# A change to a kernel

A Trainium2 kernel in raw Bass. Each change is traced through the code before it is run; then its result is given, and at the end why.

## The inputs

From the reference program:

~~~python
kernel_name = 'mk_xattn_ffn_d1_seqx_r8_0f091e'
~~~

The reference program's inputs, by name, type and shape:

~~~text
x: float32 [2, 512, 128]
ctx_1024: float32 [2, 77, 128]
mask_Bx1xSxS2_ik1: int32 [2, 1, 512, 77]
L0_xattn_Wv: float32 [8, 8]
L0_xattn_Wk: float32 [8, 8]
L0_xattn_Wq: float32 [8, 8]
L0_xattn_Wo: float32 [128, 128]
L0_xattn_bo: float32 [128]
L0_ffn_router_w: float32 [8, 128]
L0_ffn_w_fc: float32 [8, 512, 128]
L0_ffn_w_proj: float32 [8, 128, 512]
L0_ffn_shared_fc: float32 [512, 128]
L0_ffn_shared_proj: float32 [128, 512]
~~~

## The kernel

This version passes the check below. Parts that the changes do not touch are left out, as marked.

~~~python
from contextlib import ExitStack
import concourse.bass as bass
from concourse import mybir
F32 = mybir.dt.float32
F32R = mybir.dt.float32r
BF16 = mybir.dt.bfloat16
I32 = mybir.dt.int32
U32 = mybir.dt.uint32
ALU = mybir.AluOpType
ACT = mybir.ActivationFunctionType
AX_X = mybir.AxisListType.X
P = 128
B, S, D = 2, 512, 128
NT = B * S // P
TB = S // P
H, HD = 16, 8
SK = 77
SKP = 80
UH = H // 2
JH = 4
NU = NT * 2
UPB = TB * 2
CH = UH * SKP // P
NE = 8
NN = NE + 1
FF = 512
FT = FF // P
TOPK = 2
TLAG = 3
PNR = 4
WARM = 9
EPS = 1e-5
MASKED = -1e20
SCALE = 1.0 / float(D) ** 0.5
SMALL = 3 * HD
NDYN = (TOPK * S) // P - 1
TPH = NE + NDYN
NTILE = B * TPH
ROW = D + 4
ID, WT = D, D + 1
SKIP = 4095
GROUP = 4
GPH = -(-TPH // GROUP)
NG = B * GPH
HSLOTS = 8
RSLOTS = 4
YSLOTS = 3 * NT
XSLOTS = 20
UPBANKS = 3
SENT_FIRST = 5
def xattn_moe(nc, x, ctx_t, mask, small, wo_r, bo, w_all, out):
    ctx = ExitStack()
    with ctx:
        def sb(name, shape, dt):
            return ctx.enter_context(nc.sbuf_tensor(name, shape, dt))
        def sem(name):
            return ctx.enter_context(nc.semaphore(name))
        slots_dram = nc.dram_tensor("slots_dram", (NTILE * P, ROW), F32).ap()
        y_dram = nc.dram_tensor("y_dram", (TOPK * B * S, D), F32).ap()
        x_area = sb("x_area", [P, 3 * NT * D], F32)
        x_sb = x_area[:, 0:NT * D].rearrange("p (t d) -> p t d", d=D)
        xn = x_area[:, NT * D:2 * NT * D].rearrange("p (t d) -> p t d", d=D)
        x_bo = x_area[:, 2 * NT * D:3 * NT * D].rearrange("p (t d) -> p t d", d=D)
        y_sb = x_area[:, :].rearrange("p (i d) -> p i d", d=D)
        ctx_sb = sb("ctx_sb", [P, B * SK], F32)
        mask_sb = sb("mask_sb", [P, NT, SK], I32)
        small_sb = sb("small_sb", [P, SMALL], F32)
        wo_sb = sb("wo_sb", [P, D + NE], F32)
# ... lines 69 to 73 left out
        minus_half = sb("minus_half", [P, TB], F32)
        stats = sb("stats", [P, 2, NT, 6], F32)
        mv = sb("mv", [P, 2, NT, 2], F32)
        var_eps = sb("var_eps", [P, 2, NT], F32)
        rstd = sb("rstd", [P, 2, NT], F32)
        xn_hi = sb("xn_hi", [P, B, S], F32R)
        xn_lo = sb("xn_lo", [P, B, S], F32R)
# ... lines 81 to 87 left out
        kq_lo = sb("kq_lo", [P, B, SK], F32R)
        mask_bias = sb("mask_bias", [P, NT, SK], BF16)
        v_area = sb("v_area", [P, XSLOTS * P], F32)
        vblk = v_area[:, 0:B * 2 * CH * P].rearrange("p (c q) -> p c q", q=P)
# ... lines 92 to 103 left out
        attn_t = sb("attn_t", [P, S], F32)
        x2 = sb("x2", [P, NT, D], F32)
        xn2_t = sb("xn2_t", [P, B, S], F32)
        rows = sb("rows", [P, NT, TOPK, ROW], F32)
        empty = sb("empty", [P, ROW], F32)
        ints = sb("ints", [P, 64], I32)
        iota_e = sb("iota_e", [P, NE], F32)
        thresholds = sb("thresholds", [P, NE - 1], F32)
        k_extra = sb("k_extra", [P, NE], F32)
        iota_tile = sb("iota_tile", [P, NDYN], F32)
        before = sb("before", [P, NE, NE], F32)
# ... lines 115 to 120 left out
        w_den = sb("w_den", [P, B, TB], F32)
        sel = sb("sel", [P, B, TOPK, TB, NE], BF16)
        sel_sum = sb("sel_sum", [P, B, NE], BF16)
        first_slot = sb("first_slot", [P, B, TOPK, TB], F32)
        over = sb("over", [P, NE, NE - 1], F32)
        extra = sb("extra", [P, B, NE], F32)
        below = sb("below", [P, NE, NE], F32)
        base_tile = sb("base_tile", [P, B, NE], F32)
        shift0 = sb("shift0", [P, NE], F32)
        moved = sb("moved", [P, TB, NE], F32)
        slot_e = sb("slot_e", [P, TB, NE], F32)
        slot_sel = sb("slot_sel", [P, TOPK, TB, NE], F32)
        slot_f = sb("slot_f", [P, TOPK, TB], F32)
        slot = sb("slot", [P, B, TOPK, TB], U32)
        tile_end = sb("tile_end", [1, NE], F32)
        tile_cmp = sb("tile_cmp", [1, NDYN, NE - 1], F32)
        tile_net = sb("tile_net", [1, B, 8], I32)
        w = sb("w", [P, NN, 2 * FF], F32)
        g_area = sb("g_area", [P, NTILE * ROW], F32)
        xg = g_area[:, :].rearrange("p (i c) -> p i c", c=ROW)
        y_in = g_area[:, 0:TOPK * NT * D].rearrange("p (k t d) -> p k t d", k=TOPK, d=D)
        hid = sb("hid", [P, HSLOTS, S], F32)
        upper_f = hid[:, 0, 0:P]
        ps = ctx.enter_context(nc.psum_tensor("ps", [P, 8, 512], F32))
        PROB_BANK = (4, 5)
        PV_BANK, MISC_BANK = 6, 7
        X_BANK = (6, 7, 4, 5)
        UP_BANK = (0, 1, 2)
        Y_BANK = (3, 4)
        XT_BANK = (5, 6)
        SHARED_BANK = (3, 5)
        x_in = [sem("x_in0"), sem("x_in1")]
        mask_in = [sem("mask_in0"), sem("mask_in1")]
        ctx_in, small_in, wo_in, bo_in = (sem(n) for n in ("ctx_in", "small_in", "wo_in", "bo_in"))
        w_in = [sem(f"w_in{n}") for n in range(NN)]
        extra_in = [sem(f"extra_in{j}") for j in range(NDYN)]
        xg_in = [sem(f"xg_in{g}") for g in range(NG)]
        y_in_done = [sem("y_in0"), sem("y_in1")]
        slots_set = sem("slots_set")
        y_out = [sem("y_out0"), sem("y_out1")]
        slots_done = [sem("slots_done0"), sem("slots_done1")]
        out_done = sem("out_done")
        pool_step, dve_step = sem("pool_step"), sem("dve_step")
        ident_ready, const_ready, bd_ready, head_ready = (sem(n) for n in (
            "ident_ready", "const_ready", "bd_ready", "head_ready"))
        bias_ready, xbo_ready, vblk_t_ready = sem("bias_ready"), sem("xbo_ready"), sem("vblk_t_ready")
        var_ready, rstd_ready, xn_ready = sem("var_ready"), sem("rstd_ready"), sem("xn_ready")
        xt_done, xn_hi_done, xn_lo_done = sem("xt_done"), sem("xn_hi_done"), sem("xn_lo_done")
        kv_done, kv_read, kq_done, kq_split, warm_ready = (sem(n) for n in (
            "kv_done", "kv_read", "kq_done", "kq_split", "warm_ready"))
        kblk_ready = [[sem(f"kblk_ready{b}{half}") for half in range(2)] for b in range(B)]
        vt_done, vblk_ready = sem("vt_done"), sem("vblk_ready")
        score_done, max_done, sub_done, exp_done, sum_done, rec_done, norm_done = (sem(n) for n in (
            "score_done", "max_done", "sub_done", "exp_done", "sum_done", "rec_done", "norm_done"))
        pt_done, pt_read, pv_half, attn_read, proj_o = (sem(n) for n in (
            "pt_done", "pt_read", "pv_half", "attn_read", "proj_o"))
        x2_done, xt2_done, xn2_read = sem("x2_done"), sem("xt2_done"), sem("xn2_read")
        empty_ready, table_ready = sem("empty_ready"), sem("table_ready")
        logit_done, gap_done, gap_exp_done, sel_done, sel_sum_done = (sem(n) for n in (
            "logit_done", "gap_done", "gap_exp_done", "sel_done", "sel_sum_done"))
        rank_done, weight_done, copy_done, slot_done, net_done = (sem(n) for n in (
            "rank_done", "weight_done", "copy_done", "slot_done", "net_done"))
        up_done, relu_done, square_done, down_done = (sem(n) for n in (
            "up_done", "relu_done", "square_done", "down_done"))
        base_done, y_read, xgt_done, xgt_read, total_done = (sem(n) for n in (
            "base_done", "y_read", "xgt_done", "xgt_read", "total_done"))
        def at_least(eng, s, n):
            if n > 0:
                eng.wait_ge(s, n)
        def heads_of(bank):
            return ps[:, bank, 0:JH * SK].rearrange("p (j k) -> p j k", k=SK)
        def key_blocks(eng, dst, src, b, half):
            heads = slice(half * UH, half * UH + UH)
            eng.wait_ge(kq_split, 2)
            eng.tensor_tensor(dst[:, b, heads, :],
                              src[:, b, :].bitcast(F32).unsqueeze(1).broadcast_to([P, UH, SK]),
                              head_mask[:, heads].unsqueeze(2).broadcast_to([P, UH, SK]), ALU.mult)\
               .then_inc(kblk_ready[b][half], 1)
        def weights_of(i):
            j = i % TPH
            return w[:, 1 + j, :] if j < NE else w_spare[:, j - NE, :]
        def tiles_of(g):
            b, q = g // GPH, g % GPH
            return range(b * TPH + q * GROUP, b * TPH + min(TPH, (q + 1) * GROUP))
        def group_of(i):
            j = i % TPH
            return i // TPH * GPH + j // GROUP, j % GROUP == 1
        def block_of(i):
            return FT + i
        LAST_BLOCKS = FT + NTILE
        def downs(u):
            if u < FT:
                return 1
            return u - FT + 2 if u < LAST_BLOCKS else NTILE + 2
        def rank_ps():
            return ps[:, MISC_BANK, 64:64 + TB * NE].rearrange("p (t e) -> p t e", e=NE)
        def count_ps():
            return ps[:, MISC_BANK, 128:128 + NE]
        def load_y(eng, y_v, k):
            eng.wait_ge(y_out[0], 16 * TPH)
            eng.wait_ge(y_out[1], 16 * TPH)
            for h in range(2):
                tiles = slice(h * TB, (h + 1) * TB)
                eng.dma_start(y_in[:, k, tiles, :], y_v[:, k, tiles, :]).then_inc(y_in_done[h], 16)
        block = ctx.enter_context(nc.Block())
        @block.sync
        def _(sp):
            x_v = x.rearrange("(t p) d -> p t d", p=P)
            sp.dma_start(x_sb[:, 0:TB, :], x_v[:, 0:TB, :]).then_inc(x_in[0], 16)
            sp.dma_start(ctx_sb[:, :], ctx_t).then_inc(ctx_in, 16)
            mask_v = mask.rearrange("(t p) k -> p t k", p=P)
            for b in range(B):
                sp.dma_start(mask_sb[:, b * TB:(b + 1) * TB, :], mask_v[:, b * TB:(b + 1) * TB, :])\
                  .then_inc(mask_in[b], 16)
            sp.dma_start(x_sb[:, TB:NT, :], x_v[:, TB:NT, :]).then_inc(x_in[1], 16)
            sp.dma_start(wo_sb[:, :], wo_r).then_inc(wo_in, 16)
            sp.dma_start(bo_sb[:, :], bo.partition_broadcast(P)).then_inc(bo_in, 16)
            sp.wait_ge(empty_ready, 1)
            sp.dma_start(slots_dram.rearrange("(i p) c -> p i c", p=P),
                         empty[:, :].unsqueeze(1).broadcast_to([P, NTILE, ROW])).then_inc(slots_set, 16)
            for n in range(NN):
                sp.dma_start(w[:, n, :], w_all[n, :, :]).then_inc(w_in[n], 16)
            slots_v = slots_dram.rearrange("(i p) c -> p i c", p=P)
            for b in range(B):
                sp.wait_ge(slots_done[b], 16 * TOPK * TB)
                for g in range(b * GPH, (b + 1) * GPH):
                    i = tiles_of(g)
                    sp.dma_start(xg[:, i[0]:i[-1] + 1, :], slots_v[:, i[0]:i[-1] + 1, :]).then_inc(xg_in[g], 16)
                sp.wait_ge(net_done, b + 1)
                sp.wait_ge(attn_read, B)
                for j in range(NDYN):
                    i = b * TPH + NE + j
                    if b > 0:
                        sp.wait_ge(down_done, downs(block_of(i - TPH)))
                    n = sp.value_load(tile_net[0:1, b, j:j + 1], min_val=0, max_val=NE - 1)
                    sp.dma_start(weights_of(i), w_all[bass.ds(n + 1, 1), :, :].rearrange("n p c -> p (n c)"))\
                      .then_inc(extra_in[j], 16)
            y_v = y_dram.rearrange("(k t p) d -> p k t d", k=TOPK, p=P)
            out_v = out.rearrange("(t p) d -> p t d", p=P)
            load_y(sp, y_v, 0)
            sp.wait_ge(total_done, 1)
            sp.dma_start(out_v[:, 0:TB, :], x2[:, 0:TB, :]).then_inc(out_done, 16)
            sp.wait_ge(out_done, 16 * 2)
        @block.gpsimd
        def _(pool):
            steps = [0]
            def link(ins):
                steps[0] += 1
                ins.then_inc(pool_step, 1)
                pool.wait_ge(pool_step, steps[0])
            link(pool.memset(head_mask[:, :], 1.0))
            link(pool.affine_select(out=head_mask[:, :], in_=head_mask[:, :], compare_op=ALU.is_ge, fill=0.0,
                                    base=0, pattern=[[-HD, H]], channel_multiplier=1))
            pool.affine_select(out=head_mask[:, :], in_=head_mask[:, :], compare_op=ALU.is_ge, fill=0.0,
                               base=HD - 1, pattern=[[HD, H]], channel_multiplier=-1).then_inc(head_ready, 1)
            link(pool.memset(ident[:, :], 0.0))
            pool.affine_select(out=ident[:, :], in_=ident[:, :], compare_op=ALU.not_equal, fill=1.0,
                               base=0, pattern=[[-1, P]], channel_multiplier=1).then_inc(ident_ready, 1)
            link(pool.memset(minus_half[:, :], -0.5))
            def root_inverse(i, which, g):
                pool.wait_ge(var_ready, i + 1)
                pool.tensor_tensor(rstd[:, which, g * TB:(g + 1) * TB], var_eps[:, which, g * TB:(g + 1) * TB],
                                   minus_half[:, :], ALU.pow).then_inc(rstd_ready, 1)
            def mask_to_bias(first, last):
                pool.wait_ge(mask_in[first // TB], 16)
                pool.tensor_scalar(mask_bias[:, first:last, :], mask_sb[:, first:last, :],
                                   0.0, MASKED, ALU.is_equal, ALU.mult).then_inc(bias_ready, 1)
            pool.wait_ge(ident_ready, 1)
            pool.tensor_copy(ident_bf[:, :], ident[:, :]).then_inc(ident_ready, 1)
            pool.memset(empty[:, :], 0.0).then_inc(pool_step, 1)
            steps[0] += 1
            pool.wait_ge(pool_step, steps[0])
            pool.memset(empty[:, ID:ID + 1].bitcast(I32), SKIP).then_inc(empty_ready, 1)
            root_inverse(0, 0, 0)
            mask_to_bias(0, 1)
# ... lines 296 to 300 left out
            def normalise(k):
                pool.wait_ge(rec_done, k + 1)
                at_least(pool, pt_done, 2 * (k - PNR + 1))
                pool.tensor_tensor(prob_n[:, k % PNR, :, 0:SK], prob[:, k % 2, :, :],
                                   s_rec[:, k % 2, :].unsqueeze(2).broadcast_to([P, UH, SK]),
                                   ALU.mult).then_inc(norm_done, 1)
            def add_bias(b):
                pool.wait_ge(bo_in, 16)
                pool.wait_ge(x_in[b], 16)
                tiles = slice(b * TB, (b + 1) * TB)
                pool.tensor_tensor(x_bo[:, tiles, :], x_sb[:, tiles, :],
                                   bo_sb[:, :].unsqueeze(1).broadcast_to([P, TB, D]), ALU.add)\
                    .then_inc(xbo_ready, 1)
            def v_blocks(b):
                pool.wait_ge(kv_read, 2)
                pool.tensor_tensor(vblk_t[:, b, :, 0:SK], v_t[:, b, :].unsqueeze(1).broadcast_to([P, H, SK]),
                                   head_mask[:, :].unsqueeze(2).broadcast_to([P, H, SK]),
                                   ALU.mult).then_inc(vblk_t_ready, 1)
            def tables():
                pool.iota(ints[:, 0:16], pattern=[[1024, TOPK], [P, NT]], base=0, channel_multiplier=1)
                pool.iota(ints[:, 16:24], pattern=[[1, NE]], base=0, channel_multiplier=0)
                pool.iota(ints[:, 24:31], pattern=[[P, NE - 1]], base=P, channel_multiplier=0)
                pool.iota(ints[:, 32:40], pattern=[[-P, NE]], base=(NE - 1) * P, channel_multiplier=0)
                link(pool.iota(ints[:, 40:40 + NDYN], pattern=[[1, NDYN]], base=0, channel_multiplier=0))
                for k in range(TOPK):
                    pool.tensor_copy(rows[:, :, k, ID:ID + 1].rearrange("p t c -> p (t c)").bitcast(I32),
                                     ints[:, NT * k:NT * (k + 1)])
                pool.tensor_copy(iota_e[:, :], ints[:, 16:24])
                pool.tensor_copy(thresholds[:, :], ints[:, 24:31])
                pool.tensor_copy(k_extra[:, :], ints[:, 32:40])
                pool.tensor_copy(iota_tile[:, :], ints[:, 40:40 + NDYN])
                pool.memset(ones[:, :], 1.0)
                pool.memset(rows[:, :, :, WT + 1:ROW], 0.0)
                pool.memset(upper_f, 1.0)
                link(pool.memset(before[:, :, :], 1.0))
                pool.affine_select(out=before[:, :, :], in_=before[:, :, :], compare_op=ALU.is_ge, fill=0.0,
                                   base=-1, pattern=[[1, NE], [-1, NE]], channel_multiplier=0)
                link(pool.affine_select(out=upper_f, in_=upper_f, compare_op=ALU.is_ge, fill=0.0,
                                        base=-1, pattern=[[1, P]], channel_multiplier=-1))
                pool.tensor_copy(upper[:, :], upper_f).then_inc(table_ready, 1)
            v_blocks(0)
            for k in range(NU):
                if k == 14:
                    root_inverse(2, 1, 0)
                normalise(k)
                if k == 4:
                    mask_to_bias(TB, NT)
                if k in (3, 8):
                    key_blocks(pool, kblk_lo, kq_lo, 1, k // 8)
                if k == 0:
                    v_blocks(1)
                if k == 6:
                    tables()
                if k == 9:
                    add_bias(0)
                if k == 12:
                    add_bias(1)
            def send_rows(b, first, last):
                pool.wait_ge(slots_set, 16)
                pool.wait_ge(weight_done, b + 1)
                pool.wait_ge(copy_done, b + 1)
                pool.wait_ge(slot_done, b + 1)
                for i in range(first, last):
                    k, t = i // TB, i % TB
                    pool.indirect_dma_start(
                        out=slots_dram, out_offset=bass.IndirectOffsetOnAxis(ap=slot[:, b, k, t:t + 1], axis=0),
                        in_=rows[:, b * TB + t, k, :], in_offset=None).then_inc(slots_done[b], 16)
            send_rows(0, 0, SENT_FIRST)
            root_inverse(3, 1, 1)
            send_rows(0, SENT_FIRST, TOPK * TB)
            send_rows(1, 0, TOPK * TB)
            for i in range(NTILE):
                pool.wait_ge(y_read, i + 1)
                pool.indirect_dma_start(
                    out=y_dram, out_offset=bass.IndirectOffsetOnAxis(ap=xg[:, i, ID:ID + 1].bitcast(U32), axis=0),
                    in_=y_sb[:, i % YSLOTS, :], in_offset=None, bounds_check=TOPK * B * S - 1, oob_is_err=False)\
                    .then_inc(y_out[i // TPH], 16)
        @block.scalar
        def _(act):
# ... lines 380 to 393 left out
            def spread_keys(dst, src, b, half):
                act.wait_ge(kq_split, 2)
                for head in range(half * UH, half * UH + UH):
                    last = act.activation(dst[:, b, head, :], src[:, b, :].bitcast(F32), ACT.Copy,
                                          scale=head_mask[:, head:head + 1])
                last.then_inc(kblk_ready[b][half], 1)
            spread_keys(kblk_hi, kq_hi, 0, 1)
            spread_keys(kblk_lo, kq_lo, 0, 1)
            def exps(k):
                act.wait_ge(sub_done, k + 1)
                at_least(act, norm_done, k - 1)
                act.activation(prob[:, k % 2, :, :], s_sub[:, k % 2, :, :], ACT.Exp, scale=SCALE)\
                    .then_inc(exp_done, 1)
            def read_transposed(k):
                b, half, qt = k // UPB, k % UPB // TB, k % TB
                if b > 0:
                    act.wait_ge(pv_half, half + 1)
                at = 0
                for i, cnt in enumerate((3, CH - 3)):
                    act.wait_ge(pt_done, 2 * k + i + 1)
                    act.activation(prob_t[:, half, at:at + cnt, qt * P:(qt + 1) * P],
                                   ps[:, PROB_BANK[i], 0:cnt * P].rearrange("p (c q) -> p c q", q=P),
                                   ACT.Copy).then_inc(pt_read, 1)
                    at += cnt
            def read_attn(b):
                act.wait_ge(pv_half, 2 * b + 2)
                if b > 0:
                    act.wait_ge(proj_o, b)
                act.activation(attn_t[:, :], ps[:, PV_BANK, :], ACT.Copy).then_inc(attn_read, 1)
            def read_xn2(b):
                act.wait_ge(xt2_done, TB * (b + 1))
                act.activation(xn2_t[:, b, :], ps[:, MISC_BANK, :], ACT.Copy).then_inc(xn2_read, 1)
            def copy_rows(b):
                tiles = slice(b * TB, (b + 1) * TB)
                act.wait_ge(xn_ready, TB * (B + b + 1))
                act.activation(rows[:, tiles, 1, 0:D], rows[:, tiles, 0, 0:D], ACT.Copy).then_inc(copy_done, 1)
            def gap_exps(b):
                act.wait_ge(gap_done, b + 1)
                act.activation(gap_exp[:, b, :], gap[:, b, :], ACT.Exp).then_inc(gap_exp_done, 1)
            for k in range(NU + TLAG):
# ... lines 434 to 449 left out
                if k == 5:
                    act.wait_ge(xt_done, NT)
                    act.activation(xn_hi[:, 1, :], ps[:, PV_BANK, :], ACT.Copy).then_inc(xn_hi_done, 1)
                if k == 16:
# ... lines 454 to 457 left out
            def relu(u):
                act.wait_ge(up_done, u + 1)
                at_least(act, square_done, u - RSLOTS + 1)
                act.activation(r[:, u % RSLOTS, :], ps[:, UP_BANK[u % UPBANKS], :], ACT.Relu).then_inc(relu_done, 1)
            def read_group(g):
                i = tiles_of(g)
                act.wait_ge(xgt_done, g + 1)
                at = i[0] % TPH
                act.activation(xg_t[:, at:at + len(i), :],
                               ps[:, XT_BANK[g % 2], 0:len(i) * P].rearrange("p (i q) -> p i q", q=P),
                               ACT.Copy).then_inc(xgt_read, 1)
            def weigh(i):
                act.wait_ge(down_done, downs(block_of(i)))
                if i == YSLOTS:
                    act.wait_ge(y_out[0], 16 * TPH)
                act.activation(y_sb[:, i % YSLOTS, :], ps[:, Y_BANK[i % 2], 0:D], ACT.Copy,
                               scale=xg[:, i, WT:WT + 1]).then_inc(y_read, 1)
            for u in range(FT):
                relu(u)
            read_xn2(1)
            copy_rows(1)
            gap_exps(1)
            read_group(0)
            for i in range(NTILE):
                relu(block_of(i))
                g, second = group_of(i)
                if second and g + 1 < NG:
                    read_group(g + 1)
                if i >= 2:
                    weigh(i - 2)
            weigh(NTILE - 2)
            weigh(NTILE - 1)
            for u in range(LAST_BLOCKS, LAST_BLOCKS + FT):
                relu(u)
            load_y(act, y_dram.rearrange("(k t p) d -> p k t d", k=TOPK, p=P), 1)
            act.wait_ge(total_done, 2)
            act.dma_start(out.rearrange("(t p) d -> p t d", p=P)[:, TB:NT, :], x2[:, TB:NT, :]).then_inc(out_done, 16)
        @block.vector
        def _(dve):
            steps = [0]
            def step(ins):
                steps[0] += 1
                ins.then_inc(dve_step, 1)
            def link(ins):
                step(ins)
                dve.wait_ge(dve_step, steps[0])
            def layer_norm_stats(which, src, g):
                for t in range(g * TB, (g + 1) * TB):
                    last = dve.bn_stats(stats[:, which, t, :], src[:, t, :])
                link(last)
                for t in range(g * TB, (g + 1) * TB):
                    last = dve.bn_aggr(mv[:, which, t, :], stats[:, which, t, :])
                link(last)
                dve.tensor_scalar(var_eps[:, which, g * TB:(g + 1) * TB], mv[:, which, g * TB:(g + 1) * TB, 1],
                                  EPS, None, ALU.add).then_inc(var_ready, 1)
            def layer_norm_apply(i, which, src, dst, g):
                dve.wait_ge(rstd_ready, i + 1)
                for t in range(g * TB, (g + 1) * TB):
                    dve.tensor_scalar(dst[:, t, :], src[:, t, :], mv[:, which, t, 0:1],
                                      rstd[:, which, t:t + 1], ALU.subtract, ALU.mult).then_inc(xn_ready, 1)
# ... lines 518 to 520 left out
            for i in range(3):
                dve.tensor_tensor(bd[:, i, :, :],
                                  small_sb[:, i * HD:(i + 1) * HD].unsqueeze(1).broadcast_to([P, H, HD]),
                                  head_mask[:, :].unsqueeze(2).broadcast_to([P, H, HD]),
                                  ALU.mult).then_inc(bd_ready, 1)
            dve.wait_ge(x_in[0], 16)
            layer_norm_stats(0, x_sb, 0)
            layer_norm_apply(0, 0, x_sb, xn, 0)
            kq = ps[:, PROB_BANK[1], 0:B * SK].rearrange("p (b k) -> p b k", k=SK)
            dve.wait_ge(kq_split, 1)
# ... lines 531 to 536 left out
            def scores_max(k):
                dve.wait_ge(score_done, k + 1)
                dve.tensor_reduce(s_max[:, k % 2, :].rearrange("p (g j) -> p g j", j=JH),
                                  ps[:, 2 * (k % 2):2 * (k % 2) + 2, 0:JH * SK]
                                  .rearrange("p g (j k) -> p g j k", k=SK), AX_X, ALU.max)\
                    .then_inc(max_done, 1)
            def scores_sub(k):
                dve.wait_ge(max_done, k + 1)
                at_least(dve, exp_done, k - 1)
                dve.tensor_tensor(s_sub[:, k % 2, :, :].rearrange("p (g j) k -> p g j k", j=JH),
                                  ps[:, 2 * (k % 2):2 * (k % 2) + 2, 0:JH * SK]
                                  .rearrange("p g (j k) -> p g j k", k=SK),
                                  s_max[:, k % 2, :].rearrange("p (g j) -> p g j", j=JH).unsqueeze(3)
                                  .broadcast_to([P, 2, JH, SK]), ALU.subtract).then_inc(sub_done, 1)
            def probs_sum(k):
                dve.wait_ge(exp_done, k + 1)
                dve.tensor_reduce(s_sum[:, k % 2, :], prob[:, k % 2, :, :], AX_X, ALU.add).then_inc(sum_done, 1)
            def probs_rec(k):
                dve.wait_ge(sum_done, k + 1)
                at_least(dve, norm_done, k - 1)
                dve.reciprocal(s_rec[:, k % 2, :], s_sum[:, k % 2, :]).then_inc(rec_done, 1)
            def residual(b):
                dve.wait_ge(proj_o, b + 1)
                dve.wait_ge(xbo_ready, b + 1)
                dve.tensor_tensor(x2[:, b * TB:(b + 1) * TB, :],
                                  ps[:, MISC_BANK, :].rearrange("p (t d) -> p t d", d=D),
                                  x_bo[:, b * TB:(b + 1) * TB, :], ALU.add).then_inc(x2_done, 1)
                dve.wait_ge(x2_done, b + 1)
            xn2 = rows[:, :, 0, 0:D]
            def route(b):
                dve.wait_ge(logit_done, b + 1)
                logits = ps[:, MISC_BANK, 0:TB * NE].rearrange("p (t e) -> p t e", e=NE)
                for t in range(TB):
                    last = dve.max(top[:, b, t, :], logits[:, t, :])
                link(last)
                for t in range(TB):
                    last = dve.max_index(top_at[:, b, t, :], top[:, b, t, :], logits[:, t, :])
                link(last)
                dve.wait_ge(table_ready, 1)
                dve.tensor_tensor(sel[:, b, :, :, :],
# ... lines 577 to 582 left out
                with nc.allow_low_precision("counts of at most eight"):
                    dve.tensor_reduce(sel_sum[:, b, :], sel[:, b, :, :, :].rearrange("p k t e -> p e k t"),
                                      mybir.AxisListType.XY, ALU.add).then_inc(sel_sum_done, 1)
                step(dve.tensor_scalar(first_slot[:, b, :, :], top_at[:, b, :, 0:TOPK].rearrange("p t k -> p k t"),
                                       float(P), float(b * TPH * P), ALU.mult, ALU.add))
            def weigh(b):
                tiles = slice(b * TB, (b + 1) * TB)
                dve.wait_ge(gap_exp_done, b + 1)
                link(dve.tensor_scalar(w_den[:, b, :], gap_exp[:, b, :], 1.0, None, ALU.add))
                link(dve.reciprocal(rows[:, tiles, 0, WT], w_den[:, b, :]))
                dve.tensor_tensor(rows[:, tiles, 1, WT], gap_exp[:, b, :], rows[:, tiles, 0, WT], ALU.mult)\
                    .then_inc(weight_done, 1)
            def over_tiles(a):
                return a.unsqueeze(1).broadcast_to([P, TB, NE])
            def assign(b):
                dve.wait_ge(rank_done, b + 1)
                link(dve.tensor_tensor(over[:, :, :], count_ps().unsqueeze(2).broadcast_to([P, NE, NE - 1]),
                                       thresholds[:, :].unsqueeze(1).broadcast_to([P, NE, NE - 1]), ALU.is_gt))
                link(dve.tensor_reduce(extra[:, b, :], over[:, :, :], AX_X, ALU.add))
                link(dve.tensor_tensor(below[:, :, :], before[:, :, :],
                                       extra[:, b, :].unsqueeze(1).broadcast_to([P, NE, NE]), ALU.mult))
                link(dve.tensor_reduce(base_tile[:, b, :], below[:, :, :], AX_X, ALU.add))
                link(dve.scalar_tensor_tensor(shift0[:, :], base_tile[:, b, :], float(P), k_extra[:, :],
                                              ALU.mult, ALU.add))
                link(dve.scalar_tensor_tensor(moved[:, :, :], rank_ps(), float(P), over_tiles(shift0[:, :]),
                                              ALU.is_ge, ALU.mult))
                link(dve.tensor_tensor(slot_e[:, :, :], moved[:, :, :], rank_ps(), ALU.add))
                link(dve.tensor_tensor(slot_sel[:, :, :, :], sel[:, b, :, :, :],
                                       slot_e[:, :, :].unsqueeze(1).broadcast_to([P, TOPK, TB, NE]), ALU.mult))
                link(dve.tensor_reduce(slot_f[:, :, :], slot_sel[:, :, :, :], AX_X, ALU.add))
                dve.tensor_tensor(slot[:, b, :, :], slot_f[:, :, :], first_slot[:, b, :, :], ALU.add)\
                    .then_inc(slot_done, 1)
            def nets(b):
                link(dve.tensor_tensor(tile_end[:, :], base_tile[0:1, b, :], extra[0:1, b, :], ALU.add))
                link(dve.tensor_tensor(tile_cmp[:, :, :],
                                       tile_end[:, 0:NE - 1].unsqueeze(1).broadcast_to([1, NDYN, NE - 1]),
                                       iota_tile[0:1, :].unsqueeze(2).broadcast_to([1, NDYN, NE - 1]), ALU.is_le))
                with nc.allow_low_precision("whole numbers below eight"):
                    dve.tensor_reduce(tile_net[:, b, 0:NDYN], tile_cmp[:, :, :], AX_X, ALU.add).then_inc(net_done, 1)
            for k in range(NU + 1):
                if k == 0:
                    dve.wait_ge(x_in[1], 16)
                    layer_norm_stats(0, x_sb, 1)
                if k < NU:
                    scores_max(k)
# ... lines 628 to 633 left out
                if k == 2:
                    layer_norm_apply(1, 0, x_sb, xn, 1)
                if k == 6:
                    dve.wait_ge(xn_hi_done, TB + 1)
                    dve.tensor_tensor(xn_lo[:, 1, :], ps[:, PV_BANK, :], xn_hi[:, 1, :].bitcast(F32),
                                      ALU.subtract).then_inc(xn_lo_done, 1)
                if k == 14:
                    residual(0)
                    layer_norm_stats(1, x2, 0)
                if k == 15:
                    layer_norm_apply(2, 1, x2, xn2, 0)
            route(0)
            weigh(0)
            assign(0)
            nets(0)
            residual(1)
            layer_norm_stats(1, x2, 1)
            def square(u):
                dve.wait_ge(relu_done, u + 1)
                if u >= HSLOTS:
                    dve.wait_ge(down_done, downs(u - HSLOTS))
                dve.tensor_tensor(hid[:, u % HSLOTS, :], r[:, u % RSLOTS, :], r[:, u % RSLOTS, :], ALU.mult)\
                    .then_inc(square_done, 1)
            def add_shared(b):
                tiles = slice(b * TB, (b + 1) * TB)
                dve.wait_ge(down_done, 1 if b == 0 else NTILE + 2)
                dve.tensor_tensor(x2[:, tiles, :], ps[:, SHARED_BANK[b], :].rearrange("p (t d) -> p t d", d=D),
                                  x2[:, tiles, :], ALU.add).then_inc(base_done, 1)
            square(0)
            layer_norm_apply(3, 1, x2, xn2, 1)
            for u in range(1, FT):
                square(u)
            route(1)
            weigh(1)
            add_shared(0)
            assign(1)
            nets(1)
            for u in range(FT, LAST_BLOCKS + FT):
                square(u)
            add_shared(1)
            for h in range(2):
                tiles = slice(h * TB, (h + 1) * TB)
                dve.wait_ge(y_in_done[h], 16 * TOPK)
                link(dve.tensor_tensor(x2[:, tiles, :], x2[:, tiles, :], y_in[:, 0, tiles, :], ALU.add))
                dve.tensor_tensor(x2[:, tiles, :], x2[:, tiles, :], y_in[:, 1, tiles, :], ALU.add)\
                    .then_inc(total_done, 1)
        @block.tensor
        def _(pe):
            def three(out_ap, w_h, w_l, m, m_l, start, stop):
                pe.matmul(out_ap, lhsT=w_h, rhs=m, start=start, stop=False)
                pe.matmul(out_ap, lhsT=w_h, rhs=m_l, start=False, stop=False)
                return pe.matmul(out_ap, lhsT=w_l, rhs=m, start=False, stop=stop)
            pe.wait_ge(warm_ready, 1)
            def keep_warm(count):
                for _ in range(count):
                    pe.matmul(ps[:, 3, :], lhsT=warm[:, 0:P], rhs=warm[:, :], start=True, stop=True)
            keep_warm(WARM)
            pe.wait_ge(bd_ready, 3)
            pe.wait_ge(ctx_in, 16)
            def bd_of(i):
                return bd[:, i, :, :].rearrange("p h e -> p (h e)")
            pe.matmul(ps[:, PROB_BANK[0], 0:B * SK], lhsT=bd_of(0), rhs=ctx_sb[:, :], start=True, stop=True)
            pe.matmul(ps[:, PROB_BANK[0], 256:256 + B * SK], lhsT=bd_of(2), rhs=ctx_sb[:, :],
                      start=True, stop=True).then_inc(kv_done, 1)
# ... lines 698 to 700 left out
            def transpose_x(i, src, g, bank, done):
                for t in range(TB):
                    pe.wait_ge(xn_ready, TB * i + t + 1)
                    pe.transpose(ps[:, bank, t * P:(t + 1) * P], src[:, g * TB + t, :], ident[:, :])\
                        .then_inc(done, 1)
# ... lines 706 to 716 left out
            def scores(k):
# ... lines 718 to 729 left out
                for i in range(2):
                    g = 2 * half + i
                    dst = heads_of(2 * (k % 2) + i)
                    q = slice(qt * P, (qt + 1) * P)
                    pe.matmul(dst, lhsT=ident_bf[:, :],
                              rhs=mask_bias[:, b * TB + qt, :].unsqueeze(1).broadcast_to([P, JH, SK]),
                              start=True, stop=False)
                    heads = slice(g * JH, (g + 1) * JH)
                    last = three(dst, xn_hi[:, b, q], xn_lo[:, b, q],
                                 kblk_hi[:, b, heads, :], kblk_lo[:, b, heads, :], False, True)
                last.then_inc(score_done, 1)
            def transpose_probs(k):
                pe.wait_ge(norm_done, k + 1)
                pe.wait_ge(const_ready, 2)
                at_least(pe, pt_read, 2 * k)
                rows_n = prob_n[:, k % PNR, :, :].rearrange("p h k -> p (h k)")
                for c in range(CH):
                    i, at = (0, c) if c < 3 else (1, c - 3)
                    ins = pe.transpose(ps[:, PROB_BANK[i], at * P:(at + 1) * P],
                                       rows_n[:, c * P:(c + 1) * P], ident[:, :])
                    if c in (2, CH - 1):
                        ins.then_inc(pt_done, 1)
            def pv(b, c):
                half = c // CH
                if c % CH == 0:
                    pe.wait_ge(pt_read, 2 * (UPB * b + TB * (half + 1)))
                    if b > 0 and c == 0:
                        pe.wait_ge(attn_read, b)
                pe.wait_ge(vblk_ready, (b * 2 * CH + c) // 4 + 1)
                ins = pe.matmul(ps[:, PV_BANK, :], lhsT=vblk[:, b * 2 * CH + c, :],
                                rhs=prob_t[:, half, c % CH, :], start=(c == 0), stop=(c == 2 * CH - 1))
                if c % CH == CH - 1:
                    ins.then_inc(pv_half, 1)
            def project_out(b):
                pe.wait_ge(attn_read, b + 1)
                if b == 0:
                    pe.wait_ge(wo_in, 16)
                    pe.wait_ge(vblk_ready, 5)
                else:
                    pe.wait_ge(slot_done, b)
                for t in range(TB):
                    last = pe.matmul(ps[:, MISC_BANK, t * P:(t + 1) * P], lhsT=attn_t[:, t * P:(t + 1) * P],
                                     rhs=wo_sb[:, 0:D], start=True, stop=True)
                last.then_inc(proj_o, 1)
            xn2 = rows[:, :, 0, 0:D]
            def logits(b):
                pe.wait_ge(xn2_read, b + 1)
                for t in range(TB):
                    last = pe.matmul(ps[:, MISC_BANK, t * NE:(t + 1) * NE],
                                     lhsT=xn2_t[:, b, t * P:(t + 1) * P],
                                     rhs=wo_sb[:, D:D + NE], start=True, stop=True)
                last.then_inc(logit_done, 1)
# ... lines 782 to 833 left out
            def first_shared(b):
                return 0 if b == 0 else LAST_BLOCKS
            def up_shared(b):
                pe.wait_ge(xn2_read, b + 1)
                for f in range(FT):
                    u = first_shared(b) + f
                    if u == 0:
                        pe.wait_ge(sub_done, NU)
                        pe.wait_ge(w_in[0], 16)
                    at_least(pe, relu_done, u - UPBANKS + 1)
                    pe.matmul(ps[:, UP_BANK[u % UPBANKS], :], lhsT=w[:, 0, f * P:(f + 1) * P], rhs=xn2_t[:, b, :],
                              start=True, stop=True).then_inc(up_done, 1)
            def down_shared(b, first, last):
                if first == 0:
                    pe.wait_ge(square_done, first_shared(b) + FT)
                    if b == 1:
                        pe.wait_ge(xgt_read, NG)
                for t in range(first, last):
                    for f in range(FT):
                        ins = pe.matmul(ps[:, SHARED_BANK[b], t * P:(t + 1) * P],
                                        lhsT=hid[:, (first_shared(b) + f) % HSLOTS, t * P:(t + 1) * P],
                                        rhs=w[:, 0, FF + f * P:FF + (f + 1) * P], start=(f == 0), stop=(f == FT - 1))
                if last == TB:
                    ins.then_inc(down_done, 1)
            def transpose_group(g):
                pe.wait_ge(xg_in[g], 16)
                at_least(pe, xgt_read, g - 1)
                if g == 0:
                    pe.wait_ge(pt_read, 2 * NU)
                if g == 1:
                    pe.wait_ge(attn_read, B)
                for i in tiles_of(g):
                    last = pe.transpose(ps[:, XT_BANK[g % 2], i % TPH % GROUP * P:(i % TPH % GROUP + 1) * P], xg[:, i, 0:D],
                                        ident[:, :])
                last.then_inc(xgt_done, 1)
            def up(i):
# ... lines 870 to 874 left out
                if j < NE:
                    pe.wait_ge(w_in[1 + j], 16)
                else:
                    pe.wait_ge(extra_in[j - NE], 16 * (i // TPH + 1))
                wt = weights_of(i)
                for f in range(FT):
# ... lines 881 to 883 left out
            def down(i):
                u = block_of(i)
                pe.wait_ge(square_done, u + 1)
                if i == 0:
                    pe.wait_ge(base_done, 1)
                elif i > 1:
                    pe.wait_ge(y_read, i - 1)
                wt = weights_of(i)
                for f in range(FT):
                    last = pe.matmul(ps[:, Y_BANK[i % 2], 0:D], lhsT=hid[:, u % HSLOTS, f * P:(f + 1) * P],
                                     rhs=wt[:, FF + f * P:FF + (f + 1) * P], start=(f == 0), stop=(f == FT - 1))
                last.then_inc(down_done, 1)
# ... lines 896 to 917 left out
def kernel(x, ctx_1024, mask_Bx1xSxS2_ik1, L0_xattn_Wv, L0_xattn_Wk, L0_xattn_Wq, L0_xattn_Wo, L0_xattn_bo,
# ... lines 919 to 937 left out
    for name, a in arrays.items():
        arrays[name] = a = np.ascontiguousarray(a)
        args.append(nc.dram_tensor(name, a.shape, mybir.dt.from_np(a.dtype), kind="ExternalInput").ap())
    args.append(nc.dram_tensor("out", (B * S, D), F32, kind="ExternalOutput").ap())
# ... lines 942 to 945 left out
~~~

## The check

Each version is built for the chip and then run in the instruction-level simulator with its race detector on. The run must end, and the outputs must be finite and agree with the reference within bounds. A version can fail by a data race, a semaphore race, a deadlock, NaN or inf, wrong values, a read of memory that it has not written, or a refusal by the build. The simulator fills memory that was never written with NaN and refuses most reads of bytes that still belong to an earlier tile. The race detector takes semaphore waits and drains, with what follows from them, as order. Queue order serves between TensorE's matmuls and transposes, except in the row-tile case below; on another engine it does not order a compute instruction's write after an earlier compute instruction's read, whatever the distance. It also counts as data races, when nothing orders them, two engines on one PSUM bank and 32-partition quadrant, reads included; two matmuls from different row tiles of one tiling mode into one bank and quadrant; and two Pool instructions in which different Q7 cores both read or both write the same 16 partitions, the cores being counted from each operand's start partition. A wait on an engine's compute instruction covers its earlier compute instructions. Most reads of SBUF or PSUM bytes last written under another tensor's name are refused, padding included.

## Change 1, to the kernel above

~~~diff
--- before.py
+++ after.py
@@ -45,6 +45,8 @@
 HSLOTS = 8
 RSLOTS = 4
 YSLOTS = 3 * NT
+SET_AFTER = (3, 6)
+FIRST_ADDED = 26
 XSLOTS = 20
 UPBANKS = 3
 SENT_FIRST = 5
@@ -138,7 +140,8 @@
         w = sb("w", [P, NN, 2 * FF], F32)
         g_area = sb("g_area", [P, NTILE * ROW], F32)
         xg = g_area[:, :].rearrange("p (i c) -> p i c", c=ROW)
-        y_in = g_area[:, 0:TOPK * NT * D].rearrange("p (k t d) -> p k t d", k=TOPK, d=D)
+        y_in = [g_area[:, b * TPH * ROW:b * TPH * ROW + TOPK * TB * D].rearrange("p (k t d) -> p k t d", k=TOPK, d=D)
+                for b in range(B)]
         hid = sb("hid", [P, HSLOTS, S], F32)
         upper_f = hid[:, 0, 0:P]
         ps = ctx.enter_context(nc.psum_tensor("ps", [P, 8, 512], F32))
@@ -156,7 +159,7 @@
         extra_in = [sem(f"extra_in{j}") for j in range(NDYN)]
         xg_in = [sem(f"xg_in{g}") for g in range(NG)]
         y_in_done = [sem("y_in0"), sem("y_in1")]
-        slots_set = sem("slots_set")
+        slots_set = [sem("slots_set0"), sem("slots_set1")]
         y_out = [sem("y_out0"), sem("y_out1")]
         slots_done = [sem("slots_done0"), sem("slots_done1")]
         out_done = sem("out_done")
@@ -216,30 +219,33 @@
             return ps[:, MISC_BANK, 64:64 + TB * NE].rearrange("p (t e) -> p t e", e=NE)
         def count_ps():
             return ps[:, MISC_BANK, 128:128 + NE]
-        def load_y(eng, y_v, k):
-            eng.wait_ge(y_out[0], 16 * TPH)
-            eng.wait_ge(y_out[1], 16 * TPH)
-            for h in range(2):
-                tiles = slice(h * TB, (h + 1) * TB)
-                eng.dma_start(y_in[:, k, tiles, :], y_v[:, k, tiles, :]).then_inc(y_in_done[h], 16)
+        def rows_of(a):
+            return a.rearrange("(b p t) d -> p b t d", b=B, p=P)
+        def load_y(eng, b, k):
+            eng.wait_ge(y_out[b], 16 * TPH)
+            rows_k = rows_of(y_dram[k * B * S:(k + 1) * B * S, :])
+            eng.dma_start(y_in[b][:, k, :, :], rows_k[:, b, :, :]).then_inc(y_in_done[b], 16)
         block = ctx.enter_context(nc.Block())
         @block.sync
         def _(sp):
-            x_v = x.rearrange("(t p) d -> p t d", p=P)
-            sp.dma_start(x_sb[:, 0:TB, :], x_v[:, 0:TB, :]).then_inc(x_in[0], 16)
+            x_v = rows_of(x)
+            sp.dma_start(x_sb[:, 0:TB, :], x_v[:, 0, :, :]).then_inc(x_in[0], 16)
             sp.dma_start(ctx_sb[:, :], ctx_t).then_inc(ctx_in, 16)
-            mask_v = mask.rearrange("(t p) k -> p t k", p=P)
+            mask_v = rows_of(mask)
             for b in range(B):
-                sp.dma_start(mask_sb[:, b * TB:(b + 1) * TB, :], mask_v[:, b * TB:(b + 1) * TB, :])\
-                  .then_inc(mask_in[b], 16)
-            sp.dma_start(x_sb[:, TB:NT, :], x_v[:, TB:NT, :]).then_inc(x_in[1], 16)
+                sp.dma_start(mask_sb[:, b * TB:(b + 1) * TB, :], mask_v[:, b, :, :]).then_inc(mask_in[b], 16)
+            sp.dma_start(x_sb[:, TB:NT, :], x_v[:, 1, :, :]).then_inc(x_in[1], 16)
             sp.dma_start(wo_sb[:, :], wo_r).then_inc(wo_in, 16)
             sp.dma_start(bo_sb[:, :], bo.partition_broadcast(P)).then_inc(bo_in, 16)
             sp.wait_ge(empty_ready, 1)
-            sp.dma_start(slots_dram.rearrange("(i p) c -> p i c", p=P),
-                         empty[:, :].unsqueeze(1).broadcast_to([P, NTILE, ROW])).then_inc(slots_set, 16)
             for n in range(NN):
+                if n > 0:
+                    sp.wait_ge(w_in[n - 1], 16)
                 sp.dma_start(w[:, n, :], w_all[n, :, :]).then_inc(w_in[n], 16)
+                if n in SET_AFTER:
+                    b = SET_AFTER.index(n)
+                    sp.dma_start(slots_dram.rearrange("(i p) c -> p i c", p=P)[:, b * TPH:(b + 1) * TPH, :],
+                                 empty[:, :].unsqueeze(1).broadcast_to([P, TPH, ROW])).then_inc(slots_set[b], 16)
             slots_v = slots_dram.rearrange("(i p) c -> p i c", p=P)
             for b in range(B):
                 sp.wait_ge(slots_done[b], 16 * TOPK * TB)
@@ -252,15 +258,20 @@
                     i = b * TPH + NE + j
                     if b > 0:
                         sp.wait_ge(down_done, downs(block_of(i - TPH)))
+                    if j >= 2:
+                        sp.wait_ge(extra_in[j - 2], 16 * (b + 1))
                     n = sp.value_load(tile_net[0:1, b, j:j + 1], min_val=0, max_val=NE - 1)
                     sp.dma_start(weights_of(i), w_all[bass.ds(n + 1, 1), :, :].rearrange("n p c -> p (n c)"))\
                       .then_inc(extra_in[j], 16)
-            y_v = y_dram.rearrange("(k t p) d -> p k t d", k=TOPK, p=P)
-            out_v = out.rearrange("(t p) d -> p t d", p=P)
-            load_y(sp, y_v, 0)
+            out_v = rows_of(out)
+            for k in range(TOPK):
+                load_y(sp, 0, k)
             sp.wait_ge(total_done, 1)
-            sp.dma_start(out_v[:, 0:TB, :], x2[:, 0:TB, :]).then_inc(out_done, 16)
-            sp.wait_ge(out_done, 16 * 2)
+            sp.dma_start(out_v[:, 0, :, :], x2[:, 0:TB, :]).then_inc(out_done, 16)
+            load_y(sp, 1, 0)
+            sp.wait_ge(total_done, 2)
+            sp.dma_start(out_v[:, 1, 0:TB // 2, :], x2[:, TB:TB + TB // 2, :]).then_inc(out_done, 16)
+            sp.wait_ge(out_done, 16 * 3)
         @block.gpsimd
         def _(pool):
             steps = [0]
@@ -317,7 +328,7 @@
                                    head_mask[:, :].unsqueeze(2).broadcast_to([P, H, SK]),
                                    ALU.mult).then_inc(vblk_t_ready, 1)
             def tables():
-                pool.iota(ints[:, 0:16], pattern=[[1024, TOPK], [P, NT]], base=0, channel_multiplier=1)
+                pool.iota(ints[:, 0:16], pattern=[[B * S, TOPK], [S, B], [1, TB]], base=0, channel_multiplier=TB)
                 pool.iota(ints[:, 16:24], pattern=[[1, NE]], base=0, channel_multiplier=0)
                 pool.iota(ints[:, 24:31], pattern=[[P, NE - 1]], base=P, channel_multiplier=0)
                 pool.iota(ints[:, 32:40], pattern=[[-P, NE]], base=(NE - 1) * P, channel_multiplier=0)
@@ -356,7 +367,7 @@
                 if k == 12:
                     add_bias(1)
             def send_rows(b, first, last):
-                pool.wait_ge(slots_set, 16)
+                pool.wait_ge(slots_set[b], 16)
                 pool.wait_ge(weight_done, b + 1)
                 pool.wait_ge(copy_done, b + 1)
                 pool.wait_ge(slot_done, b + 1)
@@ -489,9 +500,9 @@
             weigh(NTILE - 1)
             for u in range(LAST_BLOCKS, LAST_BLOCKS + FT):
                 relu(u)
-            load_y(act, y_dram.rearrange("(k t p) d -> p k t d", k=TOPK, p=P), 1)
-            act.wait_ge(total_done, 2)
-            act.dma_start(out.rearrange("(t p) d -> p t d", p=P)[:, TB:NT, :], x2[:, TB:NT, :]).then_inc(out_done, 16)
+            load_y(act, 1, 1)
+            act.wait_ge(total_done, 3)
+            act.dma_start(rows_of(out)[:, 1, TB // 2:TB, :], x2[:, TB + TB // 2:NT, :]).then_inc(out_done, 16)
         @block.vector
         def _(dve):
             steps = [0]
@@ -668,15 +679,21 @@
             add_shared(0)
             assign(1)
             nets(1)
+            def add_terms(b, first, last):
+                tiles = slice(b * TB + first, b * TB + last)
+                dve.wait_ge(y_in_done[b], 16 * TOPK)
+                for k in range(TOPK):
+                    ins = dve.tensor_tensor(x2[:, tiles, :], x2[:, tiles, :], y_in[b][:, k, first:last, :], ALU.add)
+                    if k < TOPK - 1:
+                        link(ins)
+                ins.then_inc(total_done, 1)
             for u in range(FT, LAST_BLOCKS + FT):
                 square(u)
+                if u == block_of(FIRST_ADDED):
+                    add_terms(0, 0, TB)
             add_shared(1)
-            for h in range(2):
-                tiles = slice(h * TB, (h + 1) * TB)
-                dve.wait_ge(y_in_done[h], 16 * TOPK)
-                link(dve.tensor_tensor(x2[:, tiles, :], x2[:, tiles, :], y_in[:, 0, tiles, :], ALU.add))
-                dve.tensor_tensor(x2[:, tiles, :], x2[:, tiles, :], y_in[:, 1, tiles, :], ALU.add)\
-                    .then_inc(total_done, 1)
+            add_terms(1, 0, TB // 2)
+            add_terms(1, TB // 2, TB)
         @block.tensor
         def _(pe):
             def three(out_ap, w_h, w_l, m, m_l, start, stop):
~~~

### Trace

1. Hunks in order:
- Constants `SET_AFTER = (3, 6)` and `FIRST_ADDED = 26`.
- `y_in` becomes two views of `g_area`, one per half.
- `slots_set` becomes two semaphores.
- `load_y` takes a half and waits only `y_out[b]`; `rows_of` maps row b*512 + p*4 + t to partition p, tile t. x, mask, `y_dram` and out use it.
- The slots fill is split and placed after the weight loads n = 3 and 6; each weight load waits the one before it.
- The extra weight loads wait `extra_in[j - 2]`.
- SP's tail loads half 0 twice, stores it, loads half 1 k = 0, and stores half of half 1; the final wait is 48.
- The iota for row ids has a new pattern.
- `send_rows` waits `slots_set[b]`.
- ACT's tail loads half 1 k = 1, waits `total_done` 3 and stores two tiles.
- DVE: `add_terms(0, 0, TB)` follows the square of tile 26; after `add_shared(1)` come `add_terms(1, 0, 2)` and `add_terms(1, 2, 4)`.

2. Constants: NT = 8, TB = 4, NDYN = 7, TPH = 15, NTILE = 30, ROW = 132. `y_in[0]` is columns 0 to 1023 and `y_in[1]` is columns 1980 to 3003, out of 3960. Tiles of half 0 fill 0 to 1979. Could `y_in[0]` overwrite live `xg`? The load waits `y_out[0]` at 240, meaning all 15 scatters of half 0, whose offsets are read from `xg`. Each scatter waited `y_read`, which follows ACT's read of `WT` and the PE transposes. Half 1's `xg` lies beyond 1979, so `y_in[0]` is clear of live data.

3. Is the token map consistent? `iota` gives 1024k + 512b + t + 4p, with element order k, b, t. That is the slice `ints[:, NT * k:NT * (k + 1)]` per tile. `load_y` reads rows k*1024 + b*512 + 4p + t into `[p, k, t]`, and x, mask and out use the same map. Inside a half, the permutation changes only which slot a token takes. The printed slot arithmetic does not depend on which token sits where, although the rank lines are left out. The values agree.

4. Do half 0's reads of `y_dram` meet half 1's scatters? Half 0 reads rows 0-511 and 1024-1535. Half 1 writes 512-1023 and 1536-2047. Empty slots carry 4095, above the bound 2047. The ranges are disjoint.

5. Slots fill: half b covers rows b*1920 to b*1920 + 1919. `first_slot` adds `b * TPH * P` = 1920b, so the scatters of half b land in the filled half, after `slots_set[b]`. The xg groups of `tiles_of(g)` stay within a half, and SP loads them after `slots_done[b]` at 128. `empty` is complete before `empty_ready`. This closes.

6. SP's new waits: `w_in[n - 1]` at 16 was issued one trip earlier. `extra_in[j - 2]` at 16(b + 1) was issued two trips earlier in the same half: 16 for b = 0, 32 for b = 1. No wait is met by a later load, since the second increment is issued only after the first half's `down_done`. `y_in_done[b]` gets exactly 32, and `out_done` gets three times 16 against a wait of 48. These counts are whole.

7. Can DVE stall for ever at u = 30? `add_terms(0)` needs SP's loads, hence SP past b = 1, j = 6, which waits `down_done` for tile 14 (downs(18) = 16). It also needs `y_out[0]`, hence `weigh(14)`, done by ACT in trip i = 16 after relu of block 20. DVE has by then squared blocks to 30. `weigh(24)` also waits `y_out[0]`, supplied by Pool without DVE. The exact PE loop is left out, but the work wanted here lies ten or more tiles back. No cycle shows.

8. `add_terms(0)` reads `x2` half 0, written by `add_shared(0)`. Is that write complete in the detector's order? `square(30)` waits `relu_done` 31. ACT's `relu(30)` waited `square_done` 27, which increments on DVE instructions issued after `add_shared(0)`. A wait on a later compute instruction covers earlier ones, so the read is ordered. Inside, the k = 0 add is followed by `link(ins)`, which orders the k = 1 add.

9. `add_shared(1)` writes `x2[:, 4:8, :]` with `.then_inc(base_done, 1)`. The instruction directly after it on DVE is now the first add of `add_terms(1, 0, 2)`, which reads and rewrites `x2[:, 4:6, :]`. The only wait between is `dve.wait_ge(y_in_done[b], 16 * TOPK)` with b = 1. Before the change, the half 0 adds stood between, and their `link(...)` waited on `dve_step`, which covered `add_shared(1)`. That block has moved to u = 30.

10. Does `y_in_done[1]` at 32 imply that `add_shared(1)` finished? Its increments come from SP's and ACT's loads. SP's follows `total_done` 1 (the u = 30 adds) and `y_out[1]`. ACT's follows its last `relu` (u = 37, which waits `square_done` 34) and `y_out[1]`. `y_out[1]` comes from Pool's scatters, which wait `y_read`, which comes from ACT's `weigh`. `weigh(29)` waits `down_done` at downs(33) = 31. None of this waits `base_done` 2 or any DVE instruction from `add_shared(1)` on. The only printed wait on `base_done` is PE's, at value 1, for tile 0.

11. Does DVE queue order help? The Trainium skill's VectorE page says that the drain does not make a same-engine read after write safe, and that a semaphore, an intervening op or strict ordering is what removes the stale read. Here the two instructions are adjacent, and a wait on an unrelated semaphore is no wait on the producer. The kernel itself waits on such pairs everywhere: `link`, and `dve.wait_ge(x2_done, b + 1)` in `residual`. The read after write on `x2` tiles 4 and 5, and the write after write on the same bytes, have no order.

12. The later pieces: `add_terms(1, 2, 4)` follows the `link` of the first piece, so that wait covers `add_shared(1)` for tiles 6 and 7. Stores wait `total_done` 2 and 3, which cover their tiles. No other gap appears.

13. Forecast: the one fault is the missing order between `add_shared(1)` and the first add of half 1, left behind when the linked half 0 adds moved away. It holds on every schedule. The addressing, the semaphore counts and the deadlock questions all close, so a data race on `x2` should be reported.

Verdict before the run: it fails with a data race (chance of passing: 5 in 100).

### Result

The version failed with a data race.

~~~text
RaceCondition: Single-core race (core 0)
READ(x2) without proper synchronization with prior op WRITE(x2) which is DVE instruction #227, but this READ is only synchronized with DVE instructions through #226.
Prior Instruction I-1492 : DVE TensorTensor wait:S[down_done]>=32 out=[dt.float32@x2_set+512:[[1024, 128], [1, 512]]] in=[dt.float32@ps_set+2560:[[4096, 128], [1, 512]], dt.float32@x2_set+512:[[1024, 128], [1, 512]]] op=AluOpType.add  update:S[base_done]++1
Current Instruction I-1494 : DVE TensorTensor wait:S[y_in1]>=32 out=[dt.float32@x2_set+512:[[1024, 128], [1, 256]]] in=[dt.float32@x2_set+512:[[1024, 128], [1, 256]], dt.float32@g_area_set+1980:[[3960, 128], [1, 256]]] op=AluOpType.add  update:S[dve_step]++1
~~~

## Trying a fix

Steps 9 to 11 found this fault: prior I-1492, DVE #227, is `add_shared(1)`, and I-1494, the first add of `add_terms(1, 0, TB // 2)`, is synchronised only through #226. A wait on `base_done`, which I-1492 increments, must stand before the adds, so `add_terms` takes it.

~~~diff
--- before.py
+++ after.py
@@ -682,4 +682,5 @@
             def add_terms(b, first, last):
                 tiles = slice(b * TB + first, b * TB + last)
+                dve.wait_ge(base_done, b + 1)
                 dve.wait_ge(y_in_done[b], 16 * TOPK)
                 for k in range(TOPK):
~~~

`base_done` gets one increment from `add_shared(0)` and one from `add_shared(1)`, so waits for 1 and 2 are met by the write of the same half, which stands earlier in DVE's program. No cycle can form, since `add_shared(1)` itself waits only `down_done` 32. The later piece and the stores gain no new dependence beyond this. The remaining risk is a second race in the tail that the first one hid, in `g_area` or on the output, though the printed waits cover those. Chance of passing: 93 in 100.

The patched version passed the check.

The run confirms that the race on `x2` is gone and that none behind it shows in the simulator; the patched version was not run on a chip. The patch cures the fault and gives up no part of the change. Of its three waits only the first for half 1 is needed: step 8 already orders half 0, and the last piece follows that wait. One wait for `base_done` 2 directly after `add_shared(1)` would also do.

## Why change 1 failed

The deciding rule, from the check's terms and the Trainium skill's VectorE page, is that queue order alone does not make a Vector engine read of bytes that the same engine wrote safe; the check takes as order a semaphore wait or a drain that covers the producer. Before the change, the `link` waits of the half 0 adds stood between `add_shared(1)` and the half 1 adds and covered it.

Chip harm is unclear, not run: that page measured a stale tail of about 32 bf16 columns, whereas this add reads the first 256 of 512 fp32 elements.

The trace in hindsight. The forecast of the change was right. Step 9 decided it by finding the new neighbour of `add_shared(1)` and the lost `link`; step 10 closed the way out by following `y_in_done[1]` back to `y_out[1]` and `square_done` 34, short of `base_done` 2. The pass of the patched version settles the doubts on the token map, the split fill, the `g_area` overlay and a stall at u = 30, so far as the simulator goes. Steps 3 and 7 touched left-out rank and PE lines and said so; the finding did not rest on them.

To carry over. When a block is moved out from between two instructions of the Vector engine, list the waits that leave with it. Where an instruction before the gap and one after it touch the same bytes, and at least one of them writes, check that they are still ordered by a drain or by a wait that follows from the increment of the earlier instruction or of a later compute instruction of that engine.
